# A change to a kernel

A Trainium2 kernel in Tile. Each change is traced through the code before it is run; then its result is given, and at the end why.

## The kernel

This version passes the check below. Parts that the changes do not touch are left out, as marked.

~~~python
# ... lines 1 to 5 stand in the diff
from concourse.bass import IndirectOffsetOnAxis
from concourse.masks import make_identity
from concourse._compat import with_exitstack
F32 = mybir.dt.float32
I32 = mybir.dt.int32
AF = mybir.ActivationFunctionType
OP = mybir.AluOpType
AX = mybir.AxisListType
PSUM = bass.MemoryType.PSUM
DRAM = bass.MemoryType.DRAM
P = 128
D = 256
TD = 32
GH = 4
DK = (D - TD) // GH
PROJ = D - 2 * TD
MH = 8
MD = D // MH
EPS = 1e-5
NEG = -1.0e30
LANES = 4
TE_BLOCK = 13
DEPTH = 2
QC = DK
KC = QC + GH * DK
ROW = KC + GH * DK
HV = DK + 1
ACC = GH * HV + TD
SROW = GH + ACC
def bc(ap, axis, n):
    u = ap.unsqueeze(axis)
    shape = list(u.shape)
    shape[axis] = n
    return u.to_broadcast(shape)
@with_exitstack
def gnn_mix_moe_kernel(ctx: ExitStack, tc: tile.TileContext, a, out):
    nc = tc.nc
    N = a["x"].shape[0]
    E = a["src"].shape[0]
    T = a["L0_gnn_Wk"].shape[0]
    NE, _, F = a["L0_ffn_w1"].shape
    NT = N // P + 1
    NP = NT * P
    ET = -(-E // P)
    FULL, TAIL = N // P, N % P
    rows = [P] * FULL + ([TAIL] if TAIL else [])
    NTR = len(rows)
    FC = F // P
# ... lines 54 to 59 stand in the diff
    ident = const.tile([P, P], F32, name="ident")
    make_identity(nc, ident)
    ones = const.tile([P, P], F32, name="ones")
    nc.vector.memset(ones, 1.0)
    one_c = ones[:, 0:1]
    eps_c = const.tile([P, 1], F32, name="eps_c")
    nc.vector.memset(eps_c, EPS)
    before = const.tile([P, P], F32, name="before")
    nc.gpsimd.affine_select(before, ones, pattern=[[-1, P]], compare_op=OP.is_gt, fill=0.0, base=0,
                            channel_multiplier=1)
    pcol_i = const.tile([P, 1], I32, name="pcol_i")
    nc.gpsimd.iota(pcol_i, pattern=[[0, 1]], base=0, channel_multiplier=1)
    pcol = const.tile([P, 1], F32, name="pcol")
    nc.vector.tensor_copy(pcol, pcol_i)
    spare = const.tile([P, 1], F32, name="spare")
# ... lines 75 to 83 stand in the diff
    if half:
        nc.sync.dma_start(X[:, :half, :], a["x"][:half * P, :].rearrange("(t p) d -> p t d", p=P))
    if FULL > half:
        nc.scalar.dma_start(X[:, half:FULL, :],
                            a["x"][half * P:FULL * P, :].rearrange("(t p) d -> p t d", p=P))
    if TAIL:
        nc.sync.dma_start(X[:TAIL, FULL, :], a["x"][FULL * P:, :])
    with tc.tile_pool(name="types", bufs=1) as tp:
        type_i = tp.tile([P, NP], I32, name="type_i")
        if NP > N:
            nc.gpsimd.memset(type_i[:, N:], -1)
        nt_in = a["node_type_19"]
        nc.scalar.dma_start(type_i[:, :N], bass.AP(tensor=nt_in.tensor, offset=nt_in.offset, ap=[[0, P], [1, N]]))
        nc.vector.tensor_copy(typeb, type_i)
    nc.vector.tensor_scalar(hot, typeb[:T, :], pcol[:T], None, op0=OP.is_equal)
    with tc.tile_pool(name="zero", bufs=1) as zp:
        ZT = (NP + P) // P
        z = zp.tile([P, SROW], F32, name="z")
        nc.gpsimd.memset(z[:, :GH], NEG)
        nc.gpsimd.memset(z[:, GH:], 0.0)
# ... lines 104 to 109 stand in the diff
            s = stats.tile([P, nc.vector.BN_STATS_DIM], F32, name=f"s_{name}", bufs=4)
            nc.vector.bn_stats(s, src[:, t, :])
            nc.vector.bn_aggr(mv[:, t, :], s)
        return mv
    def inverse_std(mv, name):
        r = stats.tile([P, NT], F32, name=f"r_{name}")
        nc.scalar.activation(r, mv[:, :, 1], AF.Sqrt, bias=eps_c)
        nc.vector.reciprocal(r, r)
        return r
    def transposed(dst, src, pool, name):
        p = pool.tile([P, 2, P], F32, name=name)
        for c in range(2):
            nc.tensor.transpose(p[:, c, :], src[:, c * P:(c + 1) * P], ident)
        nc.scalar.copy(dst, p)
    first = ctx.enter_context(ExitStack())
    turned = first.enter_context(tc.tile_pool(name="turned", bufs=1))
    XNT = turned.tile([P, 2, NP], F32, name="XNT")
    mv = moments(X, "x")
    rs = inverse_std(mv, "x")
    with tc.tile_pool(name="ps_t", bufs=2, space=PSUM) as ps_t:
        for t in range(NT):
            nc.vector.tensor_scalar(XN[:, t, :], X[:, t, :], mv[:, t, 0:1], rs[:, t:t + 1],
                                    op0=OP.subtract, op1=OP.mult)
            transposed(XNT[:, :, t * P:(t + 1) * P], XN[:, t, :], ps_t, "pt")
    def masked(pool, src, t, k):
        m = pool.tile([P, 2, P], F32, name="masked", bufs=8)
        nc.vector.scalar_tensor_tensor(m, bc(typeb[:, t * P:(t + 1) * P], 1, 2), float(k), src,
                                       op0=OP.is_equal, op1=OP.mult)
        return m
    with tc.tile_pool(name="wproj", bufs=1) as wp, tc.tile_pool(name="mproj", bufs=2) as mp, tc.tile_pool(
        name="ps_p", bufs=2, space=PSUM
    ) as ps_p:
        WC = DK + 2 * PROJ
        w = wp.tile([P, T, 2, WC], F32, name="w")
        b = wp.tile([T, WC], F32, name="b")
        def load_w(dst, src, eng):
            for c in range(2):
                eng.dma_start(dst[:, :, c, :], src[:, c * P:(c + 1) * P, :].rearrange("t p o -> p t o"))
        def fold(dst, src):
            nc.vector.tensor_tensor(dst, src[..., :DK], src[..., DK:2 * DK], OP.add)
            nc.vector.tensor_tensor(dst, dst, src[..., 2 * DK:3 * DK], OP.add)
            n = PROJ - 3 * DK
            nc.vector.tensor_tensor(dst[..., :n], dst[..., :n], src[..., 3 * DK:], OP.add)
        load_w(w[:, :, :, DK:DK + PROJ], a["L0_gnn_Wk"], nc.scalar)
        load_w(w[:, :, :, DK + PROJ:], a["L0_gnn_Wv"], nc.sync)
        nc.scalar.dma_start(b[:, DK:DK + PROJ], a["L0_gnn_bk"])
        nc.scalar.dma_start(b[:, DK + PROJ:], a["L0_gnn_bv"])
        with tc.tile_pool(name="wq", bufs=2) as wqp:
            bq = wqp.tile([T, PROJ], F32, name="bq", bufs=1)
            nc.scalar.dma_start(bq, a["L0_gnn_bq"])
            fold(b[:, :DK], bq)
            step = 5
            for k in range(0, T, step):
                n = min(step, T - k)
                wq = wqp.tile([P, step, 2, PROJ], F32, name="wq")
                load_w(wq[:, :n], a["L0_gnn_Wq"][k:k + n], nc.sync)
                fold(w[:, k:k + n, :, :DK].rearrange("p t c o -> p (t c) o"),
                     wq[:, :n].rearrange("p t c o -> p (t c) o"))
        for t in range(NT):
            cols = slice(t * P, (t + 1) * P)
            ps = ps_p.tile([P, 512], F32, name="ps")
            for k in range(T):
                m = masked(mp, XNT[:, :, cols], t, k)
                for c in range(2):
                    nc.tensor.matmul(ps[:, :WC], m[:, c, :], w[:, k, c, :], start=(k + c == 0), stop=False)
            nc.tensor.matmul(ps[:, :WC], hot[:, cols], b, start=False, stop=True)
            row = mp.tile([P, ROW], F32, name="row")
            nc.gpsimd.memset(row[:, DK + PROJ:KC], 0.0)
            nc.gpsimd.memset(row[:, KC + PROJ:], 0.0)
            nc.scalar.copy(row[:, :DK + PROJ], ps[:, :DK + PROJ])
            nc.scalar.copy(row[:, KC:KC + PROJ], ps[:, DK + PROJ:WC])
            nc.sync.dma_start(table[cols, :], row)
    with tc.tile_pool(name="mixw", bufs=1) as mw, tc.tile_pool(name="mix", bufs=2) as mx:
        wqkv = mw.tile([P, 2, 3, D], F32, name="wqkv")
        for i, k in enumerate(("wq", "wk", "wv")):
            nc.sync.dma_start(wqkv[:, :, i, :], a[f"L0_mix_{k}"].rearrange("(c p) o -> p c o", p=P))
        wo = mw.tile([P, 2, D], F32, name="wo")
        nc.sync.dma_start(wo, a["L0_mix_wo"].rearrange("(c p) o -> p c o", p=P))
        bkv = mw.tile([1, 2, D], F32, name="bkv")
        nc.scalar.dma_start(bkv[:, 0, :], a["L0_mix_bk"].unsqueeze(0))
        nc.scalar.dma_start(bkv[:, 1, :], a["L0_mix_bv"].unsqueeze(0))
        bo = mw.tile([1, D], F32, name="bo")
        nc.scalar.dma_start(bo, a["L0_mix_bo"].unsqueeze(0))
        bq_row = mw.tile([1, D], F32, name="bq_row")
        nc.scalar.dma_start(bq_row, a["L0_mix_bq"].unsqueeze(0))
        heads = mw.tile([P, P // MD], F32, name="heads")
        nc.gpsimd.affine_select(heads, ones[:, :P // MD], pattern=[[-MD, P // MD]], compare_op=OP.is_ge,
                                fill=0.0, base=0, channel_multiplier=1)
        nc.gpsimd.affine_select(heads, heads, pattern=[[MD, P // MD]], compare_op=OP.is_ge,
                                fill=0.0, base=MD - 1, channel_multiplier=-1)
        state = mw.tile([P, 2, P + P // MD], F32, name="state")
        def feature(dst, src, shape):
            low = mx.tile(shape, F32, name="low")
            nc.vector.tensor_scalar(low, src, 0.0, None, op0=OP.min)
            nc.scalar.activation(low, low, AF.Exp)
            nc.vector.scalar_tensor_tensor(dst, src, 0.0, low, op0=OP.max, op1=OP.add)
        with tc.tile_pool(name="ps_s", bufs=1, space=PSUM) as ps_s, tc.tile_pool(
            name="ps_kv", bufs=2, space=PSUM
        ) as ps_kv:
            acc = [ps_s.tile([P, 512], F32, name=f"acc{c}") for c in range(2)]
            for t, n in enumerate(rows):
                ps = ps_kv.tile([P, 512], F32, name="ps_kv")
                for c in range(2):
                    nc.tensor.matmul(ps, XNT[:, c, t * P:(t + 1) * P], wqkv[:, c, 1:3, :], start=(c == 0), stop=False)
                nc.tensor.matmul(ps, ones[0:1, :], bkv, start=False, stop=True)
                k = mx.tile([P, D], F32, name="k")
                feature(k, ps[:, :D], [P, D])
                v = mx.tile([P, 2, P + 1], F32, name="v")
                nc.gpsimd.memset(v[:, :, P:], 1.0)
                nc.scalar.copy(v[:, :, :P], ps[:, D:].rearrange("p (c e) -> p c e", c=2))
# ... lines 220 to 222 left out
            for c in range(2):
                nc.vector.tensor_tensor(
                    state[:, c, :P].rearrange("p (h e) -> p h e", e=MD),
                    acc[c][:, :P].rearrange("p (h e) -> p h e", e=MD), bc(heads, 2, MD), OP.mult)
                nc.vector.tensor_scalar(state[:, c, P:], heads, acc[c][:, P:P + 1], None, op0=OP.mult)
        with tc.tile_pool(name="ps_q", bufs=2, space=PSUM) as ps_q, tc.tile_pool(
            name="ps_m", bufs=2, space=PSUM
        ) as ps_m:
            for t0 in range(0, NT, 4):
                nt = min(4, NT - t0)
                cols = slice(t0 * P, (t0 + nt) * P)
                qT = mx.tile([P, 2, 4 * P], F32, name="qT")
                for c in range(2):
                    ps = ps_q.tile([P, 512], F32, name="ps_q")
                    for i in range(2):
                        nc.tensor.matmul(ps[:, :nt * P], wqkv[:, i, 0, c * P:(c + 1) * P], XNT[:, i, cols],
                                         start=(i == 0), stop=False)
                    nc.tensor.matmul(ps[:, :nt * P], bq_row[:, c * P:(c + 1) * P],
                                     bc(ones[0:1, :], 1, nt), start=False, stop=True)
                    feature(qT[:, c, :nt * P], ps[:, :nt * P], [P, nt * P])
                for j in range(nt):
                    t = t0 + j
                    ps = ps_m.tile([P, 2, P + P // MD], F32, name="ps_o")
                    for c in range(2):
                        nc.tensor.matmul(ps[:, c, :], qT[:, c, j * P:(j + 1) * P], state[:, c, :],
                                         start=True, stop=True)
                    nrm = mx.tile([P, 2, P // MD], F32, name="nrm")
                    nc.vector.tensor_scalar(nrm, ps[:, :, P:], 1e-6, None, op0=OP.add)
                    nc.vector.reciprocal(nrm, nrm)
                    o = mx.tile([P, D], F32, name="o")
                    nc.vector.tensor_tensor(
                        o.rearrange("p (c h e) -> p c h e", c=2, e=MD),
                        ps[:, :, :P].rearrange("p c (h e) -> p c h e", e=MD), bc(nrm, 3, MD), OP.mult)
                    oT = mx.tile([P, 2, P], F32, name="oT")
                    transposed(oT, o, ps_m, "ps_ot")
                    ps2 = ps_q.tile([P, D], F32, name="ps_y")
                    for c in range(2):
                        nc.tensor.matmul(ps2, oT[:, c, :], wo[:, c, :], start=(c == 0), stop=False)
                    nc.tensor.matmul(ps2, ones[0:1, :], bo, start=False, stop=True)
                    nc.vector.tensor_tensor(X[:, t, :], X[:, t, :], ps2, OP.add)
    first.close()
    edge_phase(tc, a, table, lanes, ident, before, spare, one_c, N, E, ET, INV_SQRT_DK)
    with tc.tile_pool(name="wout", bufs=1) as wp, tc.tile_pool(name="out", bufs=2) as op, tc.tile_pool(
        name="ps_out", bufs=2, space=PSUM
    ) as ps_out:
        wa = wp.tile([P, T, 2, D], F32, name="wa")
        gb = wp.tile([T, 3, D], F32, name="gb")
        for i, k in enumerate(("ba", "gamma", "beta")):
            nc.scalar.dma_start(gb[:, i, :], a[f"L0_gnn_{k}"])
        with tc.tile_pool(name="wa2", bufs=2) as wap:
            for k in range(T):
                h = wap.tile([P, 2, 2, D], F32, name="h")
                nc.sync.dma_start(h, a["L0_gnn_Wa"][k].rearrange("(i c p) o -> p i c o", i=2, p=P))
                nc.vector.tensor_tensor(wa[:, k], h[:, 0], h[:, 1], OP.add)
        Y = XN
        for t in range(NT):
            cols = slice(t * P, (t + 1) * P)
            ld = op.tile([P, 2, LANES, SROW], F32, name="ld")
            for d in range(2):
                for l in range(LANES):
                    nc.sync.dma_start(ld[:, d, l, :], lanes[d][l][cols, :])
            mm = op.tile([P, 2, GH], F32, name="mm")
            nc.vector.tensor_reduce(mm, ld[:, :, :, :GH].rearrange("p d l h -> p d h l"), AX.X, OP.max)
            wt = op.tile([P, 2, LANES, GH], F32, name="wt")
            nc.vector.tensor_tensor(wt, ld[:, :, :, :GH], bc(mm, 2, LANES), OP.subtract)
            nc.scalar.activation(wt, wt, AF.Exp, scale=INV_SQRT_DK)
            lw = ld.rearrange("p d l c -> p (d l) c")[:, :, GH:GH + GH * HV].rearrange("p k (h e) -> p k h e", e=HV)
            nc.vector.tensor_tensor(lw, lw, bc(wt.rearrange("p d l h -> p (d l) h"), 3, HV), OP.mult)
            sm = op.tile([P, 2, ACC], F32, name="sm")
            nc.vector.tensor_reduce(sm, ld[:, :, :, GH:].rearrange("p d l c -> p d c l"), AX.X, OP.add)
            sv = sm[:, :, :GH * HV].rearrange("p d (h e) -> p d h e", e=HV)
            rc = op.tile([P, 2, GH], F32, name="rc")
            nc.vector.tensor_scalar(rc, sv[:, :, :, DK], 1e-16, None, op0=OP.add)
            nc.vector.reciprocal(rc, rc)
            nv = op.tile([P, 2, GH * DK], F32, name="nv")
            nc.vector.tensor_tensor(nv.rearrange("p d (h e) -> p d h e", e=DK), sv[:, :, :, :DK], bc(rc, 3, DK),
                                    OP.mult)
            ag = op.tile([P, D], F32, name="ag")
            nc.vector.tensor_tensor(ag[:, :GH * DK], nv[:, 0], nv[:, 1], OP.add)
            nc.vector.tensor_tensor(ag[:, GH * DK:], sm[:, 0, GH * HV:], sm[:, 1, GH * HV:], OP.add)
            agT = op.tile([P, 2, P], F32, name="agT")
            transposed(agT, ag, ps_out, "ps_at")
            ps = ps_out.tile([P, D], F32, name="ps_yo")
            for k in range(T):
                m = masked(op, agT, t, k)
                for c in range(2):
                    nc.tensor.matmul(ps, m[:, c, :], wa[:, k, c, :], start=(k + c == 0), stop=False)
            nc.tensor.matmul(ps, hot[:, cols], gb[:, 0, :], start=False, stop=True)
            nc.vector.tensor_tensor(Y[:, t, :], XN[:, t, :], ps, OP.add)
        mv = moments(Y, "y")
        rs = inverse_std(mv, "y")
        for t in range(NT):
            ps = ps_out.tile([P, 2, D], F32, name="ps_gb")
            nc.tensor.matmul(ps, hot[:, t * P:(t + 1) * P], gb[:, 1:3, :], start=True, stop=True)
            nc.vector.tensor_scalar(Y[:, t, :], Y[:, t, :], mv[:, t, 0:1], rs[:, t:t + 1],
                                    op0=OP.subtract, op1=OP.mult)
# ... lines 319 to 436 stand in the diff
    TWO_PI = 2.0 * math.pi
    HI = 6.28125
    LO = TWO_PI - HI
    ROUND = 1.5 * 2.0 ** 23
    with ExitStack() as ctx:
        keep = ctx.enter_context(tc.tile_pool(name="ekeep", bufs=1))
        idx = keep.tile([P, 2, ET], I32, name="idx")
        nf = keep.tile([P, 2, ET], F32, name="nf")
        diff = keep.tile([P, 2, ET], F32, name="diff")
        lt = keep.tile([P, ET, 3], F32, name="lt")
        w3 = keep.tile([P, TD], F32, name="w3")
        b3 = keep.tile([P, TD], F32, name="b3")
        for dst, k in ((w3, "w_time"), (b3, "b_time")):
            s = a[f"L0_gnn_{k}"]
            nc.scalar.dma_start(dst, bass.AP(tensor=s.tensor, offset=s.offset, ap=[[0, P], [1, TD]]))
        nc.vector.tensor_scalar(b3, b3, math.pi / 2.0, None, op0=OP.add)
        FP, REST = E // ET, E % ET
        if E < P * ET:
            nc.vector.memset(idx, N)
        for d, k in enumerate(("dst", "src")):
            s = a[k]
            if FP:
                nc.sync.dma_start(idx[:FP, d, :], s[:FP * ET].rearrange("(p t) -> p t", t=ET))
            if REST:
                nc.sync.dma_start(idx[FP:FP + 1, d, :REST], s[FP * ET:].unsqueeze(0))
        nc.vector.tensor_copy(nf, idx)
        nc.vector.tensor_scalar(diff, nf, -1.0, spare, op0=OP.mult, op1=OP.add)
        with tc.tile_pool(name="eload", bufs=1) as lp:
            ea = a["edge_attr_5"]
            C = ea.shape[1]
            raw = lp.tile([P, ET, C], F32, name="raw")
            if E < P * ET:
                nc.gpsimd.memset(raw, 0.0)
            if FP:
                nc.scalar.dma_start(raw[:FP], ea[:FP * ET, :].rearrange("(p t) c -> p t c", t=ET))
            if REST:
                nc.scalar.dma_start(raw[FP:FP + 1, :REST, :], ea[FP * ET:, :].unsqueeze(0))
            nc.scalar.activation(lt, raw[:, :, 0:3], AF.Ln, bias=one_c)
        tep = ctx.enter_context(tc.tile_pool(name="te", bufs=2))
        rowp = ctx.enter_context(tc.tile_pool(name="erow", bufs=8))
        sp = ctx.enter_context(tc.tile_pool(name="estate", bufs=4))
        wk = ctx.enter_context(tc.tile_pool(name="ework", bufs=4))
        psl = ctx.enter_context(tc.tile_pool(name="ps_l", bufs=3, space=PSUM))
        psn = ctx.enter_context(tc.tile_pool(name="ps_n", bufs=2, space=PSUM))
        psm = ctx.enter_context(tc.tile_pool(name="ps_mg", bufs=3, space=PSUM))
        def embeddings(t):
            nb = min(TE_BLOCK, ET - t)
            te = tep.tile([P, TE_BLOCK, 3, TD], F32, name="te")
            kk = tep.tile([P, TE_BLOCK, 3, TD], F32, name="kk", bufs=1)
            tv = te[:, :nb].rearrange("p t k e -> p (t k) e")
            kv = kk[:, :nb].rearrange("p t k e -> p (t k) e")
            lv = lt[:, t:t + nb, :].rearrange("p t k -> p (t k)")
            nc.vector.tensor_tensor(tv, bc(lv, 2, TD), bc(w3, 1, 3 * nb), OP.mult)
            nc.vector.tensor_tensor(tv, tv, bc(b3, 1, 3 * nb), OP.add)
            nc.vector.tensor_scalar(kv, tv, 1.0 / TWO_PI, ROUND, op0=OP.mult, op1=OP.add)
            nc.vector.tensor_scalar(kv, kv, ROUND, None, op0=OP.subtract)
            nc.vector.scalar_tensor_tensor(tv, kv, -HI, tv, op0=OP.mult, op1=OP.add)
            nc.vector.scalar_tensor_tensor(tv, kv, -LO, tv, op0=OP.mult, op1=OP.add)
            nc.vector.tensor_scalar(tv, tv, math.pi, -math.pi, op0=OP.min, op1=OP.max)
            nc.scalar.activation(tv, tv, AF.Sin)
            return te
        def gather(t):
            ab = rowp.tile([P, 2, ROW], F32, name="ab")
            for s in range(2):
                nc.gpsimd.indirect_dma_start(
                    out=ab[:, s, :], out_offset=None, in_=table[:, :],
                    in_offset=IndirectOffsetOnAxis(ap=idx[:, 1 - s, t:t + 1], axis=0))
            return ab
        def logits(t, te, ab):
            pn = psn.tile([P, 2, P], F32, name="pn")
            neg = wk.tile([P, 2, P], F32, name="neg")
            same = wk.tile([P, 2, P], F32, name="same")
            cnt = wk.tile([P, 2], F32, name="cnt")
            junk = wk.tile([P, P], F32, name="junk", bufs=2)
            wr = wk.tile([P, 2], I32, name="wr")
            for d in range(2):
                nc.tensor.transpose(pn[:, d, :], nf[:, d, t:t + 1].to_broadcast([P, P]), ident)
            for d in range(2):
                n1 = nf[:, d, t:t + 1]
                nc.vector.tensor_scalar(neg[:, d, :], pn[:, d, :], n1, NEG, op0=OP.not_equal, op1=OP.mult)
                nc.vector.scalar_tensor_tensor(junk, pn[:, d, :], n1, before, op0=OP.is_equal, op1=OP.mult,
                                               accum_out=cnt[:, d:d + 1])
            nc.scalar.activation(same, neg, AF.Relu, bias=one_c)
            nc.vector.scalar_tensor_tensor(cnt, cnt, 1.0, diff[:, :, t], op0=OP.min, op1=OP.mult)
            nc.vector.tensor_tensor(wr, cnt, nf[:, :, t], OP.add)
            tail = bass.AP(tensor=ab.tensor, offset=ab.offset + PROJ - 3 * DK,
                           ap=[list(ab.ap[0]), [ROW, 2], [GH * DK, 3], [1, TD]])
            nc.vector.tensor_tensor(tail, tail, bc(te[:, 1:3, :], 2, 3), OP.add)
            prod = wk.tile([P, 2, GH, DK], F32, name="prod", bufs=2)
            for d in range(2):
                nc.vector.tensor_tensor(prod[:, d], ab[:, d, QC:KC].rearrange("p (h e) -> p h e", e=DK),
                                        bc(ab[:, 1 - d, :QC], 1, GH), OP.mult)
            att = wk.tile([P, 2, GH], F32, name="att")
            nc.vector.tensor_reduce(att, prod, AX.X, OP.add)
            mx = wk.tile([P, 2, GH], F32, name="mx")
            for d in range(2):
                pl = psl.tile([P, GH, P], F32, name="pl")
                for h in range(GH):
                    nc.tensor.transpose(pl[:, h, :], att[:, d, h:h + 1].to_broadcast([P, P]), ident)
                for h in range(GH):
                    nc.vector.tensor_tensor_reduce(junk, pl[:, h, :], neg[:, d, :], 1.0, 3.0 * NEG, OP.add, OP.max,
                                                   mx[:, d, h:h + 1])
            return same, wr, att, mx
        def merge(t, te, ab, same, wr, att, mx):
            lane = [lanes[d][t % LANES] for d in range(2)]
            g = sp.tile([P, 2, SROW], F32, name="g")
            for d in range(2):
                nc.gpsimd.indirect_dma_start(
                    out=g[:, d, :], out_offset=None, in_=lane[d][:, :],
                    in_offset=IndirectOffsetOnAxis(ap=idx[:, d, t:t + 1], axis=0))
# ... lines 547 to 549 left out
            for k, old in enumerate((att, g[:, :, :GH])):
                nc.vector.tensor_tensor(ex[:, k], old, new[:, :, :GH], OP.subtract)
            nc.scalar.activation(ex, ex, AF.Exp, scale=scale)
            val = wk.tile([P, 2, ACC], F32, name="val")
            vv = val[:, :, :GH * HV].rearrange("p d (h e) -> p d h e", e=HV)
            nc.vector.tensor_tensor(vv[:, :, :, :DK], ab[:, :, KC:].rearrange("p d (h e) -> p d h e", e=DK),
                                    bc(ex[:, 0], 3, DK), OP.mult)
            nc.scalar.copy(vv[:, :, :, DK], ex[:, 0])
            nc.scalar.copy(val[:, :, GH * HV:], bc(te[:, 0, :], 1, 2))
            old = g[:, :, GH:GH + GH * HV].rearrange("p d (h e) -> p d h e", e=HV)
            nc.vector.tensor_tensor(old, old, bc(ex[:, 1], 3, HV), OP.mult)
            for d in range(2):
                pm = psm.tile([P, ACC], F32, name="pm")
                nc.tensor.matmul(pm, same[:, d, :], val[:, d, :], start=True, stop=True)
                nc.vector.tensor_tensor(new[:, d, GH:], g[:, d, GH:], pm, OP.add)
            for d in range(2):
                nc.gpsimd.indirect_dma_start(
                    out=lane[d][:, :], out_offset=IndirectOffsetOnAxis(ap=wr[:, d:d + 1], axis=0),
                    in_=new[:, d, :], in_offset=None)
# ... lines 569 to 579 left out
_INS = [
    "x", "src", "dst", "edge_attr_5", "node_type_19",
# ... lines 582 to 584 left out
    "L0_ffn_gate_w", "L0_ffn_gate_b", "L0_ffn_w1", "L0_ffn_b1", "L0_ffn_w2", "L0_ffn_b2", "L0_ffn_gamma",
    "L0_ffn_beta",
]
def kernel(**inputs):
    import numpy as _np
    import concourse.bacc as _bacc
    import concourse.tile as _tile
    from concourse import mybir as _mybir
    from concourse.bass_utils import run_bass_kernel_spmd as _run
# ... lines 594 to 605 left out
~~~

## The check

Each version is built for the chip and then run in the instruction-level simulator with its race detector on. The run must end, and the outputs must be finite and agree with the reference within bounds. A version can fail by a data race, a semaphore race, a deadlock, NaN or inf, wrong values, a read of memory that it has not written, or a refusal by the build. The simulator fills memory that was never written with NaN and refuses most reads of bytes that still belong to an earlier tile. Tile gives a tile its slot at its first write; tiles of one tag take their slots in the order in which the code first writes them, while other ready work may be reordered; a deadlock over slots is found when the kernel is built.

## Change 1, to the kernel above

~~~diff
--- before.py
+++ after.py
@@ -1,5 +1,5 @@
 import math
-from contextlib import ExitStack
+from contextlib import ExitStack, nullcontext
 import concourse.bass as bass
 import concourse.tile as tile
 from concourse import mybir
@@ -54,6 +54,9 @@
     INV_SQRT_DK = 1.0 / math.sqrt(DK)
     dram = ctx.enter_context(tc.tile_pool(name="dram", bufs=1, space=DRAM))
     table = dram.tile([NP, ROW], F32, name="table")
+    JT = (2 * N - NE) // P + NE
+    zbuf = dram.tile([(JT + 2) * P, D], F32, name="zbuf")
+    ybuf = dram.tile([(JT + 2) * P, D], F32, name="ybuf")
     lanes = [[dram.tile([NP + P, SROW], F32, name=f"acc_{d}_{l}") for l in range(LANES)] for d in range(2)]
     const = ctx.enter_context(tc.tile_pool(name="const", bufs=1))
     big = ctx.enter_context(tc.tile_pool(name="big", bufs=1))
@@ -75,9 +78,11 @@
     nc.vector.tensor_scalar(spare, pcol, float(NP), None, op0=OP.add)
     X = big.tile([P, NT, D], F32, name="X")
     XN = big.tile([P, NT, D], F32, name="XN")
-    typeb = big.tile([P, NP], F32, name="typeb")
-    hot = big.tile([T, NP], F32, name="hot")
     stats = ctx.enter_context(tc.tile_pool(name="stats", bufs=1))
+    typed = ctx.enter_context(ExitStack())
+    tbig = typed.enter_context(tc.tile_pool(name="tbig", bufs=1))
+    typeb = tbig.tile([P, NP], F32, name="typeb")
+    hot = tbig.tile([T, NP], F32, name="hot")
     if NP > N:
         nc.vector.memset(X[:, FULL, :], 0.0)
     half = FULL // 2
@@ -104,6 +109,10 @@
         for d in range(2):
             for l in range(LANES):
                 nc.gpsimd.dma_start(lanes[d][l].rearrange("(t p) c -> p t c", p=P), bc(z, 1, ZT))
+        zero = zp.tile([P, D], F32, name="zero")
+        nc.gpsimd.memset(zero, 0.0)
+        nc.sync.dma_start(zbuf.rearrange("(t p) d -> p t d", p=P), bc(zero, 1, JT + 2))
+        nc.sync.dma_start(ybuf[JT * P:, :].rearrange("(t p) d -> p t d", p=P), bc(zero, 1, 2))
     def moments(src, name):
         mv = stats.tile([P, NT, 2], F32, name=f"mv_{name}")
         for t in range(NT):
@@ -319,118 +328,201 @@
             nc.vector.tensor_tensor(Y[:, t, :], Y[:, t, :], ps[:, 0, :], OP.mult)
             nc.vector.tensor_tensor(Y[:, t, :], Y[:, t, :], ps[:, 1, :], OP.add)
             nc.vector.tensor_tensor(X[:, t, :], X[:, t, :], Y[:, t, :], OP.add)
-    with tc.tile_pool(name="moec", bufs=1) as mc, tc.tile_pool(name="moew", bufs=2) as mw, tc.tile_pool(
-        name="moe", bufs=2
-    ) as mo:
-        gw = mc.tile([P, 2, NE], F32, name="gw")
-        nc.sync.dma_start(gw, a["L0_ffn_gate_w"].rearrange("(c p) e -> p c e", p=P))
-        gbias = mc.tile([1, NE], F32, name="gbias")
-        nc.sync.dma_start(gbias, a["L0_ffn_gate_b"].unsqueeze(0))
+    typed.close()
+    ROUND = 1.5 * 2.0 ** 23
+    with tc.tile_pool(name="moec", bufs=1) as mc, tc.tile_pool(name="moew", bufs=1) as mw:
+        w2 = mw.tile([P, NE, FC, D], F32, name="w2")
+        for e in range(NE):
+            nc.scalar.dma_start(w2[:, e], a["L0_ffn_w2"][e].rearrange("(c p) o -> p c o", p=P))
+        b1 = mc.tile([P, FC, NE], F32, name="b1")
         b2 = mc.tile([NE, D], F32, name="b2")
         nc.sync.dma_start(b2, a["L0_ffn_b2"])
-        b1r = mc.tile([NE, F], F32, name="b1r")
-        nc.sync.dma_start(b1r, a["L0_ffn_b1"])
-        b1 = mc.tile([P, FC, NE], F32, name="b1")
-        gam = mc.tile([P, 2, D], F32, name="gam")
-        for i, k in enumerate(("gamma", "beta")):
-            src = a[f"L0_ffn_{k}"]
-            nc.scalar.dma_start(gam[:, i, :], bass.AP(tensor=src.tensor, offset=src.offset, ap=[[0, P], [1, D]]))
-        iota_i = mc.tile([P, NE], I32, name="iota_i")
-        nc.gpsimd.iota(iota_i, pattern=[[1, NE]], base=0, channel_multiplier=0)
-        iota = mc.tile([P, NE], F32, name="iota")
-        nc.vector.tensor_copy(iota, iota_i)
-        late = mc.tile([P, NE], F32, name="late")
-        nc.vector.tensor_scalar(late, iota, float(-NE), None, op0=OP.add)
+        wt = [mc.tile([P, NT], F32, name=f"wt{k}") for k in range(2)]
+        pos = [mc.tile([P, NT], I32, name=f"pos{k}") for k in range(2)]
+        owner = mc.tile([1, JT], I32, name="owner")
         ACCM = XN
-        XNT = mc.tile([P, 2, NP], F32, name="ZT")
-        mv = moments(X, "z")
-        rs = inverse_std(mv, "z")
-        L = mc.tile([P, NT, NE], F32, name="L")
-        with tc.tile_pool(name="ps_g", bufs=2, space=PSUM) as ps_g:
+        with tc.tile_pool(name="gate", bufs=1) as gp, tc.tile_pool(name="gate2", bufs=2) as g2, tc.tile_pool(
+            name="ps_g", bufs=2, space=PSUM
+        ) as ps_g, tc.tile_pool(name="ps_r", bufs=1, space=PSUM) as ps_r:
+            gw = gp.tile([P, 2, NE], F32, name="gw")
+            nc.sync.dma_start(gw, a["L0_ffn_gate_w"].rearrange("(c p) e -> p c e", p=P))
+            gbias = gp.tile([1, NE], F32, name="gbias")
+            nc.sync.dma_start(gbias, a["L0_ffn_gate_b"].unsqueeze(0))
+            b1r = gp.tile([NE, F], F32, name="b1r")
+            nc.sync.dma_start(b1r, a["L0_ffn_b1"])
+            iota_i = gp.tile([P, JT], I32, name="iota_i")
+            nc.gpsimd.iota(iota_i, pattern=[[1, JT]], base=0, channel_multiplier=0)
+            iota = gp.tile([P, JT], F32, name="iota")
+            nc.vector.tensor_copy(iota, iota_i)
+            late = gp.tile([P, NE], F32, name="late")
+            nc.vector.tensor_scalar(late, iota[:, :NE], float(-NE), None, op0=OP.add)
+            mv = moments(X, "z")
+            rs = inverse_std(mv, "z")
+            L = gp.tile([P, NT, NE], F32, name="L")
             for c in range(FC):
                 ps = ps_g.tile([P, NE], F32, name="ps_b1")
                 nc.tensor.transpose(ps, b1r[:, c * P:(c + 1) * P], ident[:NE, :NE])
                 nc.scalar.copy(b1[:, c, :], ps)
             for t in range(NT):
-                cols = slice(t * P, (t + 1) * P)
                 nc.vector.tensor_scalar(ACCM[:, t, :], X[:, t, :], mv[:, t, 0:1], rs[:, t:t + 1],
                                         op0=OP.subtract, op1=OP.mult)
-                transposed(XNT[:, :, cols], ACCM[:, t, :], ps_g, "ps_zt")
+                zT = g2.tile([P, 2, P], F32, name="zT")
+                transposed(zT, ACCM[:, t, :], ps_g, "ps_zt")
                 ps = ps_g.tile([P, NE], F32, name="ps_gl")
                 for c in range(2):
-                    nc.tensor.matmul(ps, XNT[:, c, cols], gw[:, c, :], start=(c == 0), stop=False)
+                    nc.tensor.matmul(ps, zT[:, c, :], gw[:, c, :], start=(c == 0), stop=False)
                 nc.tensor.matmul(ps, ones[0:1, :], gbias, start=False, stop=True)
                 nc.scalar.copy(L[:, t, :], ps)
             S3 = [P, NT, NE]
             tops, hots = [], []
             for i in range(2):
-                top = mc.tile([P, NT], F32, name=f"top{i}")
+                top = gp.tile([P, NT], F32, name=f"top{i}")
                 nc.vector.tensor_reduce(top, L, AX.X, OP.max)
-                at = mc.tile(S3, F32, name="at")
+                at = gp.tile(S3, F32, name="at")
                 nc.vector.tensor_tensor(at, L, bc(top, 2, NE), OP.is_equal)
                 nc.vector.tensor_tensor(at, at, bc(late, 1, NT), OP.mult)
-                first = mc.tile([P, NT], F32, name="first")
+                first = gp.tile([P, NT], F32, name="first")
                 nc.vector.tensor_reduce(first, at, AX.X, OP.min)
-                h = mc.tile(S3, F32, name=f"h{i}")
+                h = gp.tile(S3, F32, name=f"h{i}")
                 nc.vector.tensor_tensor(h, bc(late, 1, NT), bc(first, 2, NE), OP.is_equal)
                 if i == 0:
                     nc.vector.scalar_tensor_tensor(L, h, NEG, L, op0=OP.mult, op1=OP.add)
                 tops.append(top)
                 hots.append(h)
-            e2 = mc.tile([P, NT], F32, name="e2")
-            nc.vector.tensor_tensor(e2, tops[1], tops[0], OP.subtract)
-            nc.scalar.activation(e2, e2, AF.Exp)
-            w1_ = mc.tile([P, NT], F32, name="w1_")
-            nc.vector.tensor_scalar(w1_, e2, 1.0, None, op0=OP.add)
-            nc.vector.reciprocal(w1_, w1_)
-            nc.vector.tensor_tensor(e2, e2, w1_, OP.mult)
-            G = mc.tile(S3, F32, name="G")
-            nc.vector.tensor_tensor(G, hots[0], bc(w1_, 2, NE), OP.mult)
-            nc.vector.tensor_tensor(hots[1], hots[1], bc(e2, 2, NE), OP.mult)
+            nc.vector.tensor_tensor(wt[1], tops[1], tops[0], OP.subtract)
+            nc.scalar.activation(wt[1], wt[1], AF.Exp)
+            nc.vector.tensor_scalar(wt[0], wt[1], 1.0, None, op0=OP.add)
+            nc.vector.reciprocal(wt[0], wt[0])
+            nc.vector.tensor_tensor(wt[1], wt[1], wt[0], OP.mult)
+            pick = gp.tile(S3, F32, name="pick")
+            nc.vector.tensor_tensor(pick, hots[0], hots[1], OP.add)
+            past = gp.tile([P, NT], F32, name="past")
+            nc.vector.memset(past, 0.0)
+            if NP > N:
+                live = gp.tile([P, 1], F32, name="live")
+                nc.vector.tensor_scalar(live, pcol, float(TAIL), None, op0=OP.is_lt)
+                nc.vector.tensor_scalar(pick[:, FULL, :], pick[:, FULL, :], live, None, op0=OP.mult)
+                away = gp.tile([P, 1], F32, name="away")
+                nc.vector.tensor_scalar(away, pcol, float(TAIL), None, op0=OP.is_ge)
+                nc.vector.scalar_tensor_tensor(past[:, FULL:], pcol, float(JT * P), away, op0=OP.add, op1=OP.mult)
+            pv = pick.rearrange("p t e -> p (t e)")
+            rank = ps_r.tile([P, NT, NE], F32, name="rank")
+            nc.tensor.matmul(rank.rearrange("p t e -> p (t e)"), before, pv, start=True, stop=True)
+            total = ps_r.tile([P, NT, NE], F32, name="total")
+            nc.tensor.matmul(total.rearrange("p t e -> p (t e)"), ones, pv, start=True, stop=True)
+            run = [gp.tile([P, NT + 1, NE], F32, name=f"run{i}") for i in range(2)]
+            nc.vector.memset(run[0][:, 0, :], 0.0)
+            nc.vector.tensor_copy(run[0][:, 1:, :], total)
+            src, dst, step = run[0], run[1], 1
+            while step <= NT:
+                nc.vector.tensor_copy(dst[:, :step, :], src[:, :step, :])
+                nc.vector.tensor_tensor(dst[:, step:, :], src[:, step:, :], src[:, :NT + 1 - step, :], OP.add)
+                src, dst, step = dst, src, 2 * step
+            nt_e = [gp.tile([P, NE + 1], F32, name=f"nt{i}") for i in range(2)]
+            nc.vector.memset(nt_e[0][:, 0:1], 0.0)
+            nc.vector.tensor_scalar(nt_e[0][:, 1:], src[:, NT, :], 1.0 / P, (P - 1.0) / P - 0.5 + 0.5 / P,
+                                    op0=OP.mult, op1=OP.add)
+            nc.vector.tensor_scalar(nt_e[0][:, 1:], nt_e[0][:, 1:], ROUND, None, op0=OP.add)
+            nc.vector.tensor_scalar(nt_e[0][:, 1:], nt_e[0][:, 1:], ROUND, None, op0=OP.subtract)
+            sa, sb, step = nt_e[0], nt_e[1], 1
+            while step <= NE:
+                nc.vector.tensor_copy(sb[:, :step], sa[:, :step])
+                nc.vector.tensor_tensor(sb[:, step:], sa[:, step:], sa[:, :NE + 1 - step], OP.add)
+                sa, sb, step = sb, sa, 2 * step
+            ends = gp.tile([P, JT, NE], F32, name="ends")
+            nc.vector.tensor_tensor(ends, bc(sa[:, 1:], 1, JT), bc(iota, 2, NE), OP.is_le)
+            own = gp.tile([P, JT], F32, name="own")
+            nc.vector.tensor_reduce(own, ends, AX.X, OP.add)
+            nc.vector.tensor_scalar(owner, own[0:1, :], float(NE - 1), None, op0=OP.min)
+            base = gp.tile(S3, F32, name="base")
+            nc.vector.tensor_tensor(base, src[:, :NT, :], rank, OP.add)
+            first = gp.tile([P, NE], F32, name="first_e")
+            nc.vector.tensor_scalar(first, sa[:, :NE], float(P), None, op0=OP.mult)
+            nc.vector.tensor_tensor(base, base, bc(first, 1, NT), OP.add)
+            for k in range(2):
+                at = gp.tile(S3, F32, name="at")
+                nc.vector.tensor_tensor(at, hots[k], base, OP.mult)
+                ra = gp.tile([P, NT], F32, name="ra")
+                nc.vector.tensor_reduce(ra, at, AX.X, OP.add)
+                if NP > N:
+                    nc.vector.tensor_scalar(ra[:, FULL:], ra[:, FULL:], live, None, op0=OP.mult)
+                    nc.vector.scalar_tensor_tensor(ra[:, FULL:], away, float(k * P), ra[:, FULL:], op0=OP.mult,
+                                                   op1=OP.add)
+                    nc.vector.tensor_tensor(ra[:, FULL:], ra[:, FULL:], past[:, FULL:], OP.add)
+                nc.vector.tensor_copy(pos[k], ra)
+            for t in range(NT):
+                for k in range(2):
+                    s = nc.gpsimd.indirect_dma_start(
+                        out=zbuf[:, :], out_offset=IndirectOffsetOnAxis(ap=pos[k][:, t:t + 1], axis=0),
+                        in_=ACCM[:, t, :], in_offset=None)
+                    tc.declare_no_dep(s.ins, group="zrows", reason="rows of one place each")
+                    tc.add_to_no_dep_group("zrows", s.ins)
+            G = gp.tile(S3, F32, name="G")
+            nc.vector.tensor_tensor(G, hots[0], bc(wt[0], 2, NE), OP.mult)
+            nc.vector.tensor_tensor(hots[1], hots[1], bc(wt[1], 2, NE), OP.mult)
             nc.vector.tensor_tensor(G, G, hots[1], OP.add)
             for t in range(NT):
-                ps = ps_g.tile([NE, P], F32, name="ps_gt")
+                ps = ps_g.tile([NE, P], F32, name="ps_b1")
                 nc.tensor.transpose(ps, G[:, t, :], ident)
-                gT = mo.tile([NE, P], F32, name="gT")
+                gT = g2.tile([NE, P], F32, name="gT")
                 nc.scalar.copy(gT, ps)
                 ps2 = ps_g.tile([P, D], F32, name="ps_zt")
                 nc.tensor.matmul(ps2, gT, b2, start=True, stop=True)
                 nc.vector.tensor_tensor(ACCM[:, t, :], ACCM[:, t, :], ps2, OP.add)
-        with tc.tile_pool(name="ps_h", bufs=4, space=PSUM) as ps_h, tc.tile_pool(
-            name="ps_e", bufs=3, space=PSUM
-        ) as ps_e:
-            for e in range(NE):
-                w1 = mw.tile([P, 2, F], F32, name="w1")
-                nc.sync.dma_start(w1, a["L0_ffn_w1"][e].rearrange("(c p) f -> p c f", p=P))
-                w2 = mw.tile([P, FC, D], F32, name="w2")
-                nc.sync.dma_start(w2, a["L0_ffn_w2"][e].rearrange("(c p) o -> p c o", p=P))
-                for t0 in range(0, NT, 4):
-                    nt = min(4, NT - t0)
-                    cols = slice(t0 * P, (t0 + nt) * P)
-                    hT = mo.tile([P, FC, 4 * P], F32, name="hT")
-                    for f in range(FC):
-                        ps = ps_h.tile([P, 512], F32, name="ps_h")
-                        for c in range(2):
-                            nc.tensor.matmul(ps[:, :nt * P], w1[:, c, f * P:(f + 1) * P], XNT[:, c, cols],
-                                             start=(c == 0), stop=(c == 1))
-                        nc.scalar.activation(hT[:, f, :nt * P], ps[:, :nt * P], AF.Relu, bias=b1[:, f, e:e + 1])
-                    for j in range(nt):
-                        t = t0 + j
-                        ps = ps_e.tile([P, D], F32, name="ps_e")
-                        for f in range(FC):
-                            nc.tensor.matmul(ps, hT[:, f, j * P:(j + 1) * P], w2[:, f, :],
-                                             start=(f == 0), stop=(f == FC - 1))
-                        nc.vector.scalar_tensor_tensor(ACCM[:, t, :], ps, G[:, t, e:e + 1], ACCM[:, t, :],
-                                                       op0=OP.mult, op1=OP.add)
-        mv = moments(ACCM, "f")
-        rs = inverse_std(mv, "f")
-        for t, n in enumerate(rows):
-            y = mo.tile([P, D], F32, name="y")
-            nc.vector.tensor_scalar(y, ACCM[:, t, :], mv[:, t, 0:1], rs[:, t:t + 1], op0=OP.subtract, op1=OP.mult)
-            nc.vector.tensor_tensor(y, y, gam[:, 0, :], OP.mult)
-            nc.vector.tensor_tensor(y, y, gam[:, 1, :], OP.add)
-            nc.vector.tensor_tensor(y, y, X[:, t, :], OP.add)
-            nc.sync.dma_start(out[t * P:t * P + n, :], y[:n, :])
+        with tc.tile_pool(name="moe", bufs=3) as mo, tc.tile_pool(name="ps_x", bufs=2, space=PSUM) as ps_x, tc.tile_pool(
+            name="ps_h", bufs=3, space=PSUM
+        ) as ps_h, tc.tile_pool(name="ps_e", bufs=3, space=PSUM) as ps_e:
+            last = {}
+            def tile_owner(eng, j):
+                with tc.issue_after(last[eng, j - 2]) if j > 1 else nullcontext():
+                    return getattr(nc, eng).value_load(owner[0:1, j:j + 1], min_val=0, max_val=NE - 1)
+            for j in range(JT):
+                ep, ea, es = (tile_owner(eng, j) for eng in ("tensor", "scalar", "sync"))
+                w1 = mo.tile([P, 2, F], F32, name="w1")
+                last["sync", j] = nc.sync.dma_start(w1, a["L0_ffn_w1"][bass.ds(es, 1)].rearrange("e (c p) f -> p (e c) f", p=P)).ins
+                zr = mo.tile([P, D], F32, name="zr")
+                nc.sync.dma_start(zr, zbuf[j * P:(j + 1) * P, :])
+                zT = mo.tile([P, 2, P], F32, name="zT")
+                p = ps_x.tile([P, 2, P], F32, name="ps_xt")
+                for c in range(2):
+                    nc.tensor.transpose(p[:, c, :], zr[:, c * P:(c + 1) * P], ident)
+                nc.vector.tensor_copy(zT, p)
+                ps = ps_h.tile([P, FC, P], F32, name="ps_h")
+                hT = mo.tile([P, FC, P], F32, name="hT")
+                for f in range(FC):
+                    for c in range(2):
+                        nc.tensor.matmul(ps[:, f, :], w1[:, c, f * P:(f + 1) * P], zT[:, c, :], start=(c == 0), stop=(c == 1))
+                    last["scalar", j] = nc.scalar.activation(hT[:, f, :], ps[:, f, :], AF.Relu,
+                                                             bias=b1[:, f, bass.ds(ea, 1)]).ins
+                py = ps_e.tile([P, D], F32, name="ps_e")
+                for f in range(FC):
+                    last["tensor", j] = nc.tensor.matmul(
+                        py, hT[:, f, :], w2[:, bass.ds(ep, 1), f, :].rearrange("p e o -> p (e o)"),
+                        start=(f == 0), stop=(f == FC - 1)).ins
+                y = mo.tile([P, D], F32, name="y")
+                nc.vector.tensor_copy(y, py)
+                nc.scalar.dma_start(ybuf[j * P:(j + 1) * P, :], y)
+            gam = mc.tile([P, 2, D], F32, name="gam")
+            for i, k in enumerate(("gamma", "beta")):
+                src = a[f"L0_ffn_{k}"]
+                nc.scalar.dma_start(gam[:, i, :], bass.AP(tensor=src.tensor, offset=src.offset, ap=[[0, P], [1, D]]))
+            for t, n in enumerate(rows):
+                for k in range(2):
+                    yb = mo.tile([P, D], F32, name="yb")
+                    nc.gpsimd.indirect_dma_start(
+                        out=yb, out_offset=None, in_=ybuf[:, :],
+                        in_offset=IndirectOffsetOnAxis(ap=pos[k][:, t:t + 1], axis=0))
+                    nc.vector.scalar_tensor_tensor(ACCM[:, t, :], yb, wt[k][:, t:t + 1], ACCM[:, t, :],
+                                                   op0=OP.mult, op1=OP.add)
+            mv = moments(ACCM, "f")
+            rs = inverse_std(mv, "f")
+            for t, n in enumerate(rows):
+                y = mo.tile([P, D], F32, name="y")
+                nc.vector.tensor_scalar(y, ACCM[:, t, :], mv[:, t, 0:1], rs[:, t:t + 1], op0=OP.subtract, op1=OP.mult)
+                nc.vector.tensor_tensor(y, y, gam[:, 0, :], OP.mult)
+                nc.vector.tensor_tensor(y, y, gam[:, 1, :], OP.add)
+                nc.vector.tensor_tensor(y, y, X[:, t, :], OP.add)
+                nc.sync.dma_start(out[t * P:t * P + n, :], y[:n, :])
 def edge_phase(tc, a, table, lanes, ident, before, spare, one_c, N, E, ET, scale):
     nc = tc.nc
     NP = table.shape[0]
~~~

### Trace

1. The diff, in order.
- Import: adds `nullcontext`.
- DRAM pool: `JT = (2 * N - NE) // P + NE`; new `zbuf`, `ybuf`, each `[(JT + 2) * P, D]`.
- `typeb` and `hot` move to pool `tbig`, opened after `stats`.
- Zero pool: tile `zero`; all of `zbuf` and `ybuf[JT * P:]` are zeroed by DMA.
- MoE: `typed.close()`; `w2` resident for all experts; new `wt`, `pos`, `owner`; PSUM pools `ps_g` (bufs 2) and `ps_r` (`rank`, `total`); prefix sums; a scatter into `zbuf` under the no-dep group `zrows`; a loop over `JT` tiles with `value_load` on three engines; PSUM pools `ps_x`, `ps_h`, `ps_e`; a gather from `ybuf`.

2. Pools and space. `first` closes before `edge_phase`, and `typed.close()` follows the last uses of `typeb` and `hot` in the `wout` block, so pools close last-in first-out. Gate PSUM: tags `ps_b1`, `ps_zt`, `ps_gl` take 3 × 2 = 6 banks, and `rank` and `total` make 8, provided `NT * NE` ≤ 512. The old `ps_gt` now shares tag `ps_b1`, and 512 B fits a bank. Expert PSUM: 2 + 3 + 3 = 8 if `FC * P` ≤ 512. N, NE and F are not printed, so the SBUF total with `w2` (`NE * FC` KiB per partition) cannot be formed.

3. Tile count. The term is `cnt / 128 + (127/128 - 0.5 + 0.5/128)` = `cnt / 128 + 0.49609`. Counts 0, 1, 128 and 129 give 0.496, 0.504, 1.496 and 1.504, which round to 0, 1, 1 and 2: a ceiling. With all experts used, the sum of ceilings is at most `(2N + 127 NE) // 128` = `(2N - NE) // P + NE` = `JT`. The bound holds. Both scans shift by 1, 2, 4 and so on, doubling while the step is at most `NT` or `NE`, over a leading zero, so `src[:, t]` counts picks in tiles before t and `sa[:, e]` counts tiles before expert e. `owner[j]` counts ends ≤ j, clamped to `NE - 1`, which is correct. `rank` counts either earlier or later partitions, depending on the orientation of `before`; both give a permutation of 0..count−1 within a tile.

4. Pad rows. Do they collide or leave the buffer? The `past` line is `scalar_tensor_tensor(past[:, FULL:], pcol, float(JT * P), away, op0=OP.add, op1=OP.mult)`, giving `(p + JT*P) * away`. The `ra` lines mask by `live`, add `k * P * away`, then add `past`. A pad partition p lands at `JT*P + k*P + p`, which is below `(JT + 2) * P` and unique for each (k, p). In the gather, `ybuf` rows below `JT * P` are written by the j loop and the rest by the `zero` DMA, so no unwritten row is read. With `TAIL` = 0, `moments(ACCM, "f")` reads tile `FULL`, which the gate loop wrote.

5. Scatter ordering. Every (t, k, p) has its own row, so the scatters of the group need no order among themselves. The group holds only scatters; the zeroing DMA, the `zr` loads and the later write `ACCM[:, t, :] + ps2` are outside it and keep their tracked dependencies. `declare_no_dep` and `add_to_no_dep_group` are not printed, and the Trainium skill does not say how indirect writes are bounded. A race is possible here but is not shown by the printed lines.

6. Tags `at`, `first`, `ra` in `gp` have one slot. Each tile's readers come before the next tile's first write, for k = 0 and k = 1 alike, so no slot cycle forms. `first_e` is a separate tag. In `mo`, tag `y` serves both the j loop and the final loop, in code order, with three slots.

7. PSUM groups in `ps_h`. For f = 0, c = 0 starts and c = 1 stops; f = 1 then starts in the same bank. The Trainium skill, "PSUM — Partial Sum Buffer", states that a start clears the bank's written-bits but not its data. Group f is complete before group f + 1 begins, so nothing is overwritten. The ScalarE read of `ps[:, 0, :]` and the TensorE write of `ps[:, 1, :]` share a bank, and Tile serializes two engines on one bank of a tile. The old `ps2` matmul and the `py` group each start at their first matmul.

8. Operand legality. `base = src + rank` has one PSUM input; `tensor_copy(run[0][:, 1:, :], total)` likewise. `owner` is a float-to-int32 write of exact small integers on partition 0. `L0_ffn_w1[bass.ds(es, 1)]` is a DRAM-side dynamic offset on the sync queue. `w2[:, bass.ds(ep, 1), f, :]` is the moving operand with a register-held start; the Trainium skill, "SBUF — State Buffer", recognises register-held start addresses and notes that their alignment goes unchecked. Here the offset is a whole number of fp32 elements, so alignment holds.

9. The bias. `bias=b1[:, f, bass.ds(ea, 1)]` is a per-partition pointer operand, not a streamed tensor. The old line had the fixed address `b1[:, f, e:e + 1]`. The Trainium skill, "ScalarE activation tables: per-element evaluation and per-set limits", states that a pointer operand's field in the instruction is its SBUF address. The new line needs that address to come from a register, first at j = 0, f = 0. Can the field take one? The Trainium skill does not say. If it cannot, the build refuses at this line, before any simulation. This operand is the least supported one in the change.

10. Registers and issue order. `tile_owner` at j = 0 and j = 1 is unconstrained; at j = 2 each load is queued behind `last[eng, 0]`, and at j = `JT - 1` behind `last[eng, JT - 3]`. About two values per engine are live. The edges point backwards in code order on one engine, so they close no cycle. `owner` is written by VectorE before any load, under the same name.

11. Weighing. The routing arithmetic, the zeroing, the slot use and the PSUM groups all close. What remains open lies at build time: the register-offset bias of step 9, then the register-offset matmul operand, the resident `w2`, and the exactly full PSUM budgets that depend on unprinted sizes. None of these is certain, but any of them is met before the possible scatter race of step 5. The forecast is a refusal by the build, most likely at the dynamic `bias`; a pass is the next most likely outcome.

Verdict before the run: the build refuses it (chance of passing: 40 in 100).

### Result

The version passed the check. It also gave the right result on a Trainium2 chip.

## Why change 1 passed

A near version failed with a data race:

~~~text
RaceCondition: Single-core race (core 0)
WRITE(zbuf_58) without proper synchronization with prior op WRITE(zbuf_58) that updates DMASW4_49 to 9792, but this WRITE only waited on DMASW4_49 >= 9776. Both are SDMA packets (numbered per (queue, engine) ring, over the whole run, in the order their producers registered them): prior is packet #4892 on SWDGE queue 0 (qPoolDynamic) engine 5; current is packet #4893 on SWDGE queue 0 (qPoolDynamic) engine 5: same ring (engine 5), but no packet from #4892 up to (not including) #4893 carries DMB or WB, and a bit on the later packet itself orders nothing before it. Remedy: DMB or WB on the earlier [cut]
[cut]
~~~

From that version to this one:

~~~diff
--- before.py
+++ after.py
@@ -56,6 +56,6 @@
     table = dram.tile([NP, ROW], F32, name="table")
     JT = (2 * N - NE) // P + NE
-    zbuf = dram.tile([(JT + 1) * P, D], F32, name="zbuf")
-    ybuf = dram.tile([(JT + 1) * P, D], F32, name="ybuf")
+    zbuf = dram.tile([(JT + 2) * P, D], F32, name="zbuf")
+    ybuf = dram.tile([(JT + 2) * P, D], F32, name="ybuf")
     lanes = [[dram.tile([NP + P, SROW], F32, name=f"acc_{d}_{l}") for l in range(LANES)] for d in range(2)]
     const = ctx.enter_context(tc.tile_pool(name="const", bufs=1))
@@ -112,6 +112,6 @@
         zero = zp.tile([P, D], F32, name="zero")
         nc.gpsimd.memset(zero, 0.0)
-        nc.sync.dma_start(zbuf.rearrange("(t p) d -> p t d", p=P), bc(zero, 1, JT + 1))
-        nc.sync.dma_start(ybuf[JT * P:, :], zero)
+        nc.sync.dma_start(zbuf.rearrange("(t p) d -> p t d", p=P), bc(zero, 1, JT + 2))
+        nc.sync.dma_start(ybuf[JT * P:, :].rearrange("(t p) d -> p t d", p=P), bc(zero, 1, 2))
     def moments(src, name):
         mv = stats.tile([P, NT, 2], F32, name=f"mv_{name}")
@@ -447,4 +447,6 @@
                 if NP > N:
                     nc.vector.tensor_scalar(ra[:, FULL:], ra[:, FULL:], live, None, op0=OP.mult)
+                    nc.vector.scalar_tensor_tensor(ra[:, FULL:], away, float(k * P), ra[:, FULL:], op0=OP.mult,
+                                                   op1=OP.add)
                     nc.vector.tensor_tensor(ra[:, FULL:], ra[:, FULL:], past[:, FULL:], OP.add)
                 nc.vector.tensor_copy(pos[k], ra)
~~~

The riskiest place is the scatter into `zbuf`. `tc.declare_no_dep(s.ins, group="zrows", ...)` removes the order among these scatters, so every (t, k, p) needs its own row. Live rows get one from `base`, all below `JT * P`. For pad partitions p ≥ `TAIL` of tile `FULL`, the deciding line is `scalar_tensor_tensor(ra[:, FULL:], away, float(k * P), ra[:, FULL:], ...)`. With `past` it gives row `JT*P + k*P + p`, inside the `(JT + 2) * P` rows; the two extra tiles of `ybuf` are zeroed.

The near version lacked that line, so `pos[0]` and `pos[1]` both held `JT*P + p` there. The message reports two writes of `zbuf_58`, packets #4892 and #4893 on one ring, with a wait of 9776 against 9792: 16 short, one DMA's increment. It does not name the instructions, but both packets are on `qPoolDynamic`, where only the scatters write `zbuf` (the zeroing DMA is issued from `nc.sync`), and only the k = 0 and k = 1 scatters at t = `FULL` share rows.

The rule is in the message: sharing an engine and queue does not order two DMAs' writes. In the near version both writes carried the same `ACCM` bytes to rows that no `zr` load reads, so harm on a chip is unlikely (not run).

The trace in hindsight. Steps 9 and 11 went wrong. Step 9 asks "Can the field take one? The Trainium skill does not say", and step 11 makes that silence "a refusal by the build, most likely at the dynamic `bias`". No printed line forbids `bias=b1[:, f, bass.ds(ea, 1)]`. The sentence cited only describes how a pointer operand is encoded. Step 8 had already accepted register-held start addresses, and `ea` comes from `value_load` on the engine that uses it, bounded by `max_val=NE - 1`. With every traced fault closed, a pass followed. The build accepted the bias, the `ep` operand, the resident `w2` and both 8-bank budgets.

Step 5's "A race is possible here" was already closed by the unique rows of steps 3 and 4. The counts in steps 2 to 4 hold on recount.

To carry over. When indirect scatters are declared free of dependencies on each other, work out the destination row for every partition of every scatter, pad partitions included, and confirm that the rows are distinct and inside the buffer. An operand form that no printed rule forbids is an open question, not grounds for forecasting a refusal.
